# A change to a kernel

A Trainium2 kernel in raw Bass. Each change is traced through the code before it is run; then its result is given, and at the end why.

## The inputs

From the reference program:

~~~python
kernel_name = 'mk_decoder_preln_d1_seqx_r8_22faf7'
~~~

The reference program's inputs, by name, type and shape:

~~~text
x: float32 [32, 64, 256]
ctx_2048: float32 [32, 64, 256]
mask_BxSx4224_bf0: bool [32, 64, 528]
L0_attn_W_xy: float32 [512, 256]
L0_attn_ig_w: float32 [16, 16, 16]
L0_attn_ig_b: float32 [16, 16]
L0_attn_ag_w: float32 [16, 16, 16]
L0_attn_ag_b: float32 [16, 16]
L0_attn_a_param: float32 [256]
L0_attn_conv_w: float32 [4, 256]
L0_attn_conv_b: float32 [256]
L0_attn_W_resid: float32 [256, 256]
L0_xattn_wq: float32 [256, 256]
L0_xattn_wk: float32 [256, 256]
L0_xattn_wv: float32 [256, 256]
L0_xattn_wo: float32 [256, 256]
L0_ffn_Wg: float32 [8, 256, 256]
L0_ffn_Wu: float32 [8, 256, 256]
L0_ffn_Wd: float32 [8, 256, 256]
L0_ffn_Wr: float32 [256, 8]
L0_ffn_temperature: float32 [1]
~~~

## The kernel

This version passes the check below. Parts that the changes do not touch are left out, as marked.

~~~python
from contextlib import ExitStack
import concourse.bass as bass
from concourse import mybir
ALU = mybir.AluOpType
ACT = mybir.ActivationFunctionType
AX = mybir.AxisListType
F32 = mybir.dt.float32
F32R = mybir.dt.float32r
P = 128
SEQ = 64
D = 256
C = D // P
BLK = 512
TPB = BLK // P
# ... lines 15 to 23 left out
class Tally:
    def __init__(self, sem, per_block, base=0):
        self.sem, self.per_block, self.base = sem, per_block, base
    def start(self, eng):
        eng.sem_inc(self.sem, self.base)
    def at(self, b, k):
# ... lines 30 to 36 stand in the diff
    E = w_experts.shape[0]
    WE = w_experts.shape[2]
    STEPS = NB
    PAIR = 2 * STEPS
# ... lines 41 to 46 stand in the diff
            return stack.enter_context(nc.sbuf_tensor(name, shape, dt))
        def sem(name):
            return stack.enter_context(nc.semaphore(name))
        def tally(name, per_block):
            return Tally(sem(name), per_block)
        def loop_tally(name, per_step):
            return Tally(sem(name), per_step, base=1)
        x_all = sb("x_all", [P, NT, D])
        x3t_hi = sb("x3t_hi", [P, C, tokens], F32R)
# ... lines 56 to 58 left out
        w_raw = sb("w_raw", [P, WE])
        w_hi = sb("w_hi", [P, 2, WE], F32R)
        w_lo = sb("w_lo", [P, 2, WE], F32R)
        w_xy_hi = sb("w_xy_hi", [P, C, 2 * D], F32R)
        w_xy_lo = sb("w_xy_lo", [P, C, 2 * D], F32R)
        w1 = sb("w1", [P, 2 * C * P + C * D])
        w_gates = w1[:, 0:2 * C * P].rearrange("p (g c n) -> p g c n", g=2, c=C)
        w_resid = w1[:, 2 * C * P:].rearrange("p (k n) -> p k n", k=C)
        w2 = sb("w2", [P, C * D + C * E])
        w_v = w2[:, 0:C * D].rearrange("p (k n) -> p k n", k=C)
        w_r = w2[:, C * D:].rearrange("p (k n) -> p k n", k=C)
# ... lines 70 to 77 stand in the diff
        sp = sb("sp", [P, 5, C])
        temp = sb("temp", [P, 1])
        inv_temp = sb("inv_temp", [P, 1])
        exponent = sb("exponent", [P, TPB])
        earlier = sb("earlier", [P, E, E])
# ... lines 83 to 88 left out
        h_lo = sb("h_lo", [P, 2, C, BLK], F32R)
        x1t_hi, x1t_lo, x2t_hi, x2t_lo = h_hi[:, 0], h_lo[:, 0], h_hi[:, 1], h_lo[:, 1]
        xr_pad = sb("xr_pad", [P, C, SPB, PADDED])
        gelu_y = sb("gelu_y", [P, C, BLK])
        xc = sb("xc", [P, C, BLK])
        sig = sb("sig", [P, 2, C, BLK])
        gated = sb("gated", [P, C, BLK])
        a = sb("a", [P, C, BLK])
        tnh = sb("tnh", [P, C, BLK])
# ... lines 98 to 114 stand in the diff
        gsum, none_in, fsum = (sb(n, [P, TPB]) for n in ("gsum", "none_in", "fsum"))
        above, equal = (probs_t[:, n, :, :].rearrange("p m q -> p (m q)").rearrange("p (t i j) -> p t i j", t=TPB, i=E)
# ... lines 117 to 119 left out
        banks = [stack.enter_context(nc.psum_tensor(f"bank{n}", [P, BLK], F32)) for n in range(8)]
        pT = banks[0:2]
        pA = banks[2:4]
        pB = banks[4:6]
        pS = banks[6:8]
        s_x0 = sem("x_block0_in")
        s_xrest = sem("x_rest_in")
        s_w1 = sem("w1_in")
# ... lines 128 to 141 stand in the diff
        s_landed = sem("raw_weights_in")
        pool_passed = sem("pool_waits_passed")
# ... lines 144 to 150 left out
        tp_taken = tally("probs_t_taken", 2)
# ... lines 152 to 161 left out
        multsq_done = tally("multsq_done", C)
        sqrt_done = tally("sqrt_done", C)
# ... lines 164 to 177 stand in the diff
        exp_done = tally("exp_done", 2)
        sum_done = tally("sum_done", 2)
        pv_done = tally("pv_done", 2)
        x2_done = tally("x2_done", TPB)
        router_done = tally("router_done", 1)
        logits_done = tally("logits_done", 1)
        route_step = tally("route_step", 25)
        route_act = tally("route_act", 3)
        split3 = tally("x3_split", 2 * C)
        gu_done = loop_tally("gate_up_done", C)
        silu_done = loop_tally("silu_done", C)
        hraw_done = loop_tally("h_done", C)
# ... lines 190 to 194 left out
        wlo_done = loop_tally("w_lo_done", 1)
        QKO, EXPERT0 = 0, 1
# ... lines 197 to 204 left out
        block = stack.enter_context(nc.Block())
        @block.sync
# ... lines 207 to 225 stand in the diff
                    .then_inc(s_landed, 16)
            for b in range(NB):
                sp_eng.wait_ge(acc_done.sem, acc_done.at((E - 1) * STEPS + b, TPB))
                sp_eng.dma_start(out_tiles[:, TPB * b:TPB * b + TPB, :],
                                 x_all[:, TPB * b:TPB * b + TPB, :]).then_inc(s_out, 16)
            sp_eng.wait_ge(s_out, 16 * NB)
        @block.gpsimd
        def _(pool):
# ... lines 234 to 240 left out
            def split_landed(landing, n, hi, lo):
                pool.wait_ge(s_landed, landing * 16 + 16)
                pool.sem_inc(pool_passed, 1)
                pool.tensor_copy(hi, w_raw[:, 0:n]).then_inc(whi_done.sem, 1)
                pool.wait_ge(whi_done.sem, whi_done.at(landing, 1))
                pool.tensor_tensor(lo, w_raw[:, 0:n], hi.bitcast(F32), ALU.subtract).then_inc(wlo_done.sem, 1)
# ... lines 247 to 251 left out
            def input_gate(b):
                for c in range(C):
                    pool.wait_ge(conv_step.sem, conv_step.at(b, CW * (c + 1)))
                    pool.wait_ge(gate_taken.sem, gate_taken.at(b, 2 * c + 1))
                    if b > 0:
# ... lines 257 to 272 stand in the diff
                    pool.wait_ge(t_hi[2].sem, t_hi[2].at(b, c + 1))
                    pool.tensor_copy(x3t_hi[:, c, cols], x3t[:, c, :]).then_inc(split3.sem, 1)
                for c in range(C):
                    pool.wait_ge(split3.sem, split3.at(b, c + 1))
                    pool.tensor_tensor(x3t_lo[:, c, cols], x3t[:, c, :], x3t_hi[:, c, cols].bitcast(F32),
                                       ALU.subtract).then_inc(split3.sem, 1)
            def split_h(n, parity):
                for f in range(C):
                    pool.wait_ge(hraw_done.sem, hraw_done.at(n, f + 1))
                    pool.wait_ge(hhi_done.sem, hhi_done.at(n, f + 1))
                    pool.tensor_tensor(h_lo[:, parity, f, :], h_raw[parity][:, f, :],
                                       h_hi[:, parity, f, :].bitcast(F32), ALU.subtract).then_inc(hlo_done.sem, 1)
# ... lines 285 to 289 left out
            pool.memset(earlier[:], 1.0).then_inc(s_const, 1)
            pool.wait_ge(s_const, 3)
# ... lines 292 to 297 stand in the diff
                    inverse_deviation(0, 1)
                if i < NB:
# ... lines 300 to 303 left out
                    split_expert(0, 0)
                if i >= 2:
# ... lines 306 to 316 stand in the diff
                    inverse_deviation(2, i - 1)
            split_h(1, 1)
# ... lines 319 to 329 left out
        def _(act):
            for t in (silu_done, hhi_done):
                t.start(act)
            act.dma_start(vec[:], channel_vecs).then_inc(s_vec, 16)
            act.dma_start(temp[:], temperature.partition_broadcast(P)).then_inc(s_vec, 16)
            act.dma_start(w1[:], w_stage1).then_inc(s_w1, 16)
            act.dma_start(w2[:], w_stage2).then_inc(s_w2, 16)
# ... lines 337 to 339 left out
            act.activation(w_xy_hi[:].rearrange("p k n -> p (k n)"), w_raw[:, 0:C * 2 * D], ACT.Copy).then_inc(s_wxy_hi, 1)
            def copy_out(b, psum, dst, ready, k, taken):
                act.wait_ge(ready.sem, ready.at(b, k + 1))
                act.activation(dst, psum, ACT.Copy).then_inc(taken.sem, 1)
# ... lines 344 to 349 stand in the diff
                    act.wait_ge(conv_step.sem, conv_step.before(b))
                for c in range(C):
                    copy_out(b, pA[c][:].rearrange("p (s t) -> p s t", s=SPB), xr_pad[:, c, :, CW - 1:PADDED],
                             xr_done, c, xr_taken)
            def gelus(b):
                if b > 0:
                    act.wait_ge(scan_step.sem, scan_step.before(b))
# ... lines 357 to 359 left out
            def sigmoids(b, c):
                if b > 0:
                    act.wait_ge(gated_done.sem, gated_done.before(b))
# ... lines 363 to 366 left out
            def decays(b):
                act.wait_ge(s_setup, SETUP_STEPS)
                if b > 0:
                    act.wait_ge(scan_step.sem, scan_step.before(b))
# ... lines 371 to 381 left out
            def roots(b):
                for c in range(C):
# ... lines 384 to 391 stand in the diff
                    part = probs[SEQ * s:SEQ * s + SEQ, :, :, s, :]
                    act.activation(part, part, ACT.Exp, scale=SCALE).then_inc(exp_done.sem, 1)
            def take_tp(b):
                if b >= 2:
                    act.wait_ge(route_step.sem, route_step.before(b - 1))
                for n in range(2):
                    copy_out(b, pT[n][:].rearrange("p (t k q) -> p t k q", t=2, k=2),
                             probs_t[:, 2 * n:2 * n + 2, :, :], tp_done, n, tp_taken)
            def route_sigmoid(b):
                act.wait_ge(logits_done.sem, logits_done.at(b, 1))
                act.activation(inside[:], inside[:], ACT.Sigmoid).then_inc(route_act.sem, 1)
            def route_exponentials(b):
                act.wait_ge(route_step.sem, route_step.at(b, R_DIST))
                act.activation(golden[:], dist[:], ACT.Exp, scale=-10.0).then_inc(route_act.sem, 1)
                act.activation(fallback[:], dist[:], ACT.Exp, scale=-1.0 / 0.3).then_inc(route_act.sem, 1)
# ... lines 407 to 409 left out
            def round_h(n, parity):
                for f in range(C):
                    act.wait_ge(hraw_done.sem, hraw_done.at(n, f + 1))
                    act.activation(h_hi[:, parity, f, :], h_raw[parity][:, f, :], ACT.Copy).then_inc(hhi_done.sem, 1)
            take_t(0, 0, x1t_hi)
            take_xr(0)
            for i in range(NB + 1):
                if i < NB:
                    sigmoids(i, 0)
                if i >= 1:
# ... lines 420 to 429 stand in the diff
                else:
# ... lines 431 to 456 stand in the diff
                    take_xr(i + 1)
                if i >= 1:
                    exponentials(i - 1)
                if 2 <= i < NB:
                    route_exponentials(i - 2)
# ... lines 462 to 484 stand in the diff
                        silu(pair * PAIR + j, f, j % 2)
                    round_h(pair * PAIR + j, j % 2)
            for n in range((E - 2) * STEPS + LOOPED, E * STEPS):
                for f in range(C):
                    silu(n, f, n % 2)
                round_h(n, n % 2)
        @block.tensor
        def _(pe):
            for t in (gu_done, down_done):
                t.start(pe)
            def product(dst, lhs, rhs, done=None):
                for k in range(C):
                    last = pe.matmul(dst, lhs(k), rhs(k), start=(k == 0), stop=(k == C - 1))
                if done is not None:
                    last.then_inc(done.sem, 1)
            def split_product(dst, lhs_hi, lhs_lo, rhs_hi, rhs_lo, done=None):
                n = 0
                for k in range(C):
                    for p, q in ((lhs_hi, rhs_hi), (lhs_hi, rhs_lo), (lhs_lo, rhs_hi)):
                        last = pe.matmul(dst, p(k), q(k), start=(n == 0), stop=(n == 3 * C - 1))
                        n += 1
                if done is not None:
                    last.then_inc(done.sem, 1)
            def transposes(n, b):
                for c in range(C):
                    for t in range(TPB):
                        if c == 0:
                            pe.wait_ge(ln_done[n].sem, ln_done[n].at(b, t + 1))
                        last = pe.transpose(pT[c][:, P * t:P * t + P], xn[n][:, t, P * c:P * c + P], ident[:])
                    last.then_inc(t_done[n].sem, 1)
# ... lines 515 to 539 left out
            def resid(b):
                pe.wait_ge(scan_step.sem, scan_step.at(b, 4 * C))
                for t in range(TPB):
# ... lines 543 to 546 left out
                    dst = pA[t // 2][:, D * (t % 2):D * (t % 2) + D]
                    product(dst, lambda k: h[:, k, P * t:P * t + P], lambda k: w_resid[:, k, :],
                            resid_done if t % 2 else None)
            def queries(b):
                pe.wait_ge(t_lo[1].sem, t_lo[1].at(b, C))
                if b > 0:
                    pe.wait_ge(v_taken.sem, v_taken.before(b))
                for n in range(C):
                    cols = slice(P * n, P * n + P)
                    split_product(pB[n][:], lambda k: w_q_hi[:, k, cols], lambda k: w_q_lo[:, k, cols],
                                  lambda k: x2t_hi[:, k, :], lambda k: x2t_lo[:, k, :], q_done)
# ... lines 558 to 582 stand in the diff
                    pair = slice(P * t, P * t + P)
                    for m, key in enumerate((ctxt, knt)):
                        at = D * (t % 2) + P * m
                        for k in range(C):
                            last = pe.matmul(pS[t // 2][:, at:at + P], qt[:, k, pair], key[:, k, pair],
                                             start=(k == 0), stop=(k == C - 1))
                    if t % 2:
                        last.then_inc(score_done.sem, 1)
            def probs_transpose(b):
                pe.wait_ge(exp_done.sem, exp_done.at(b, 2))
                for t in range(TPB):
                    for m in range(2):
                        at = D * (t % 2) + P * m
                        last = pe.transpose(pT[t // 2][:, at:at + P],
                                            probs[:, t, m, :, :].rearrange("p s k -> p (s k)"), ident[:])
# ... lines 598 to 615 stand in the diff
            def gate_up(n, j, f):
                par, cols = (j // STEPS) % 2, slice(BLK * (j % STEPS), BLK * (j % STEPS) + BLK)
                for which in range(2):
                    def at(k):
                        start = (which * C + k) * D + P * f
                        return slice(start, start + P)
                    split_product(gu_banks(n, f)[which][:], lambda k: w_hi[:, par, at(k)], lambda k: w_lo[:, par, at(k)],
                                  lambda k: x3t_hi[:, k, cols], lambda k: x3t_lo[:, k, cols],
                                  gu_done if which else None)
            def gate_ups(n, j):
                for f in range(C):
                    pe.wait_ge(hraw_done.sem, hraw_done.at(n - 1, f + 1))
                    gate_up(n, j, f)
            def down(n, j):
                par = (j // STEPS) % 2
                pe.wait_ge(acc_done.sem, acc_done.before(n))
                pe.wait_ge(hlo_done.sem, hlo_done.at(n, C))
                for t in range(TPB):
                    def rows(f):
                        start = (2 * C + f) * D
                        return slice(start, start + D)
                    tile = slice(P * t, P * t + P)
                    split_product(down_bank(t // 2)[:, D * (t % 2):D * (t % 2) + D],
# ... lines 639 to 641 left out
            pe.wait_ge(s_ident, 2)
# ... lines 643 to 656 stand in the diff
                if i >= 1:
                    transposes(1, i - 1)
                if i < NB:
# ... lines 660 to 681 stand in the diff
                if i < NB:
                    resid(i)
# ... lines 684 to 703 stand in the diff
            transposes(2, NB - 1)
            router(NB - 1)
            gate_ups(2, 2)
            down(1, 1)
            pe.wait_ge(split3.sem, split3.at(NB - 1, 2 * C))
            gate_ups(3, 3)
            down(2, 2)
            with pe.Fori(0, E // 2 - 1) as pair:
                for j in range(LOOPED, LOOPED + PAIR):
                    if j % STEPS == 0:
                        pe.wait_ge(wlo_done.sem, wlo_done.at(pair * 2 + (EXPERT0 + j // STEPS), 1))
                    gate_ups(pair * PAIR + j, j)
                    down(pair * PAIR + (j - 1), j - 1)
            for n in range((E - 2) * STEPS + LOOPED, E * STEPS + 1):
                if n < E * STEPS:
                    if n % STEPS == 0:
                        pe.wait_ge(wlo_done.sem, wlo_done.at(EXPERT0 + n // STEPS, 1))
# ... lines 721 to 723 left out
        def _(dve):
            for t in (hraw_done, acc_done):
                t.start(dve)
            def layernorm(n, b):
                if b > 0:
                    dve.wait_ge(t_done[n].sem, t_done[n].before(b))
                if n:
                    dve.wait_ge((x1_done, x2_done)[n - 1].sem, (x1_done, x2_done)[n - 1].at(b, (2, TPB)[n - 1]))
# ... lines 732 to 739 left out
            def normalize(n, b):
                dve.wait_ge(ln_rstd[n].sem, ln_rstd[n].at(b, 1))
                for t in range(TPB):
                    dve.tensor_scalar(xn[n][:, t, :], x_all[:, TPB * b + t, :], mv[:, n, t, 0:1], rstd[:, n, t:t + 1],
                                      ALU.subtract, ALU.mult).then_inc(ln_done[n].sem, 1)
# ... lines 745 to 749 left out
            def conv(b):
                if b > 0:
                    dve.wait_ge(gate_done.sem, gate_done.before(b))
                if b > 0:
                    dve.wait_ge(gated_done.sem, gated_done.before(b))
# ... lines 755 to 772 left out
            def scan(b):
                if b > 0:
                    dve.wait_ge(resid_done.sem, resid_done.before(b))
# ... lines 776 to 794 left out
            def softmax_shift(b):
                def own(n, s):
                    return pS[n][SEQ * s:SEQ * s + SEQ, :].rearrange("p (t m s k) -> p t m s k", t=2, m=2, s=2)[:, :, :, s, :]
                for n in range(2):
                    dve.wait_ge(score_done.sem, score_done.at(b, n + 1))
# ... lines 800 to 802 left out
                for n in range(2):
                    for s in range(2):
                        dve.wait_ge(max_done.sem, max_done.at(b, 2 * n + s + 1))
                        rows = slice(SEQ * s, SEQ * s + SEQ)
                        for u in range(2):
                            t = 2 * n + u
                            ins = dve.tensor_scalar(probs[rows, t, :, s, :], own(n, s)[:, u, :, :],
                                                    smax[rows, t:t + 1], None, ALU.subtract)
                        ins.then_inc(sub_done.sem, 1)
            def softmax_sum(b):
                dve.wait_ge(exp_done.sem, exp_done.at(b, 2))
                dve.tensor_reduce(ssum[:], probs[:].rearrange("p t m s k -> p t (m s k)"), AX.X, ALU.add)\
# ... lines 815 to 820 stand in the diff
                    if t % 2 == 0:
                        dve.wait_ge(pv_done.sem, pv_done.at(b, t // 2 + 1))
                    tile = x_all[:, TPB * b + t, :]
                    dve.scalar_tensor_tensor(out=tile, in0=pS[t // 2][:, D * (t % 2):D * (t % 2) + D],
                                             scalar=sinv[:, t:t + 1], in1=tile, op0=ALU.mult, op1=ALU.add)\
                        .then_inc(x2_done.sem, 1)
            def route_logits(b):
                dve.wait_ge(router_done.sem, router_done.at(b, 1))
                dve.tensor_scalar(inside[:], pS[0][:, 0:TPB * E].rearrange("p (t e) -> p t e", t=TPB),
                                  inv_temp[:, 0:1], None, ALU.mult).then_inc(logits_done.sem, 1)
            def route_distance(b):
                dve.wait_ge(route_act.sem, route_act.at(b, 1))
                dve.tensor_scalar(zone[:], inside[:], GOLDEN_CENTER, None, ALU.subtract).then_inc(route_step.sem, 1)
                dve.wait_ge(route_step.sem, route_step.at(b, 1))
                dve.scalar_tensor_tensor(out=dist[:], in0=zone[:], scalar=-1.0, in1=zone[:], op0=ALU.mult,
                                         op1=ALU.max).then_inc(route_step.sem, 1)
                dve.wait_ge(route_step.sem, route_step.at(b, R_DIST))
                dve.tensor_scalar(zone[:], inside[:], GOLDEN_UPPER, None, ALU.is_le).then_inc(route_step.sem, 1)
                dve.wait_ge(route_step.sem, route_step.at(b, R_DIST + 1))
                dve.scalar_tensor_tensor(out=zone[:], in0=inside[:], scalar=GOLDEN_LOWER, in1=zone[:],
                                         op0=ALU.is_ge, op1=ALU.mult).then_inc(route_step.sem, 1)
            def spread(v):
                return v[:].unsqueeze(2).to_broadcast([P, TPB, E])
            def route_ranks(b):
                done = [R_DIST + 2]
                def step(ins):
                    done[0] += 1
                    ins.then_inc(route_step.sem, 1)
                    dve.wait_ge(route_step.sem, route_step.at(b, done[0]))
                fb_i = fallback[:].unsqueeze(3).to_broadcast([P, TPB, E, E])
                fb_j = fallback[:].unsqueeze(2).to_broadcast([P, TPB, E, E])
                dve.wait_ge(route_act.sem, route_act.at(b, 3))
                dve.wait_ge(route_step.sem, route_step.at(b, R_DIST + 2))
                step(dve.tensor_tensor(golden[:], golden[:], zone[:], ALU.mult))
                step(dve.tensor_reduce(gsum[:], golden[:], AX.X, ALU.add))
                step(dve.tensor_scalar(none_in[:], gsum[:], 1e-8, None, ALU.is_lt))
                step(dve.tensor_tensor(above, fb_j, fb_i, ALU.is_gt))
                step(dve.tensor_tensor(equal, fb_j, fb_i, ALU.is_equal))
                dve.wait_ge(s_const, 5)
                step(dve.tensor_tensor(equal, equal, earlier[:].unsqueeze(1).to_broadcast([P, TPB, E, E]), ALU.mult))
                step(dve.tensor_tensor(above, above, equal, ALU.add))
                step(dve.tensor_reduce(rank[:], above, AX.X, ALU.add))
                step(dve.scalar_tensor_tensor(out=fallback[:], in0=rank[:], scalar=2.0, in1=fallback[:],
                                              op0=ALU.is_lt, op1=ALU.mult))
                assert done[0] == R_RANKED
            def route_weights(b):
                done = [R_RANKED]
                def step(ins):
                    done[0] += 1
                    ins.then_inc(route_step.sem, 1)
                    dve.wait_ge(route_step.sem, route_step.at(b, done[0]))
                step(dve.tensor_reduce(fsum[:], fallback[:], AX.X, ALU.add))
                step(dve.tensor_scalar(fsum[:], fsum[:], 1e-8, None, ALU.max))
                step(dve.reciprocal(fsum[:], fsum[:]))
                step(dve.tensor_tensor(fsum[:], fsum[:], none_in[:], ALU.mult))
                step(dve.tensor_tensor(fallback[:], fallback[:], spread(fsum), ALU.mult))
                step(dve.tensor_scalar(none_in[:], none_in[:], -1.0, 1.0, ALU.mult, ALU.add))
                step(dve.tensor_tensor(golden[:], golden[:], spread(none_in), ALU.mult))
                step(dve.tensor_tensor(golden[:], golden[:], fallback[:], ALU.add))
                step(dve.tensor_reduce(gsum[:], golden[:], AX.X, ALU.add))
                step(dve.tensor_scalar(gsum[:], gsum[:], 1e-8, None, ALU.max))
                step(dve.reciprocal(gsum[:], gsum[:]))
                step(dve.tensor_tensor(combine[:, TPB * b:TPB * b + TPB, :], golden[:], spread(gsum), ALU.mult))
                assert done[0] == route_step.per_block
            def gated_up(n, f, parity):
                dve.wait_ge(silu_done.sem, silu_done.at(n, f + 1))
                dve.wait_ge(gu_done.sem, gu_done.at(n, f + 1))
                dve.tensor_tensor(h_raw[parity][:, f, :], gu_banks(n, f)[1][:], silu_g[:, parity, f, :], ALU.mult)\
                    .then_inc(hraw_done.sem, 1)
            def gated_ups(n, parity):
                dve.wait_ge(hlo_done.sem, hlo_done.before(n - 1))
                for f in range(C):
                    gated_up(n, f, parity)
            def accumulate(n, e, blk):
                dve.wait_ge(acc_done.sem, acc_done.before(n))
                for t in range(TPB):
                    if t % 2 == 0:
                        dve.wait_ge(down_done.sem, down_done.at(n, t // 2 + 1))
                    at = TPB * blk + t
                    weight = combine[:, at, e:e + 1] if isinstance(e, int) else combine[:, at, bass.ds(e, 1)]
                    dve.scalar_tensor_tensor(out=x_all[:, at, :], in0=down_bank(t // 2)[:, D * (t % 2):D * (t % 2) + D],
                                             scalar=weight, in1=x_all[:, at, :], op0=ALU.mult, op1=ALU.add)\
                        .then_inc(acc_done.sem, 1)
# ... lines 904 to 915 left out
            dve.tensor_tensor(w_xy_lo[:].rearrange("p k n -> p (k n)"), w_raw[:, 0:C * 2 * D],
                              w_xy_hi[:].rearrange("p k n -> p (k n)").bitcast(F32), ALU.subtract).then_inc(s_wxy_lo, 1)
# ... lines 918 to 936 left out
            for i in range(NB + 1):
                if i < NB - 1:
                    if i == 0:
# ... lines 940 to 950 stand in the diff
                    multiplier_squared(i)
                if 0 < i < NB - 1:
# ... lines 953 to 966 stand in the diff
                    rest_of_t(0, i + 1, x1t_hi, x1t_lo)
                if 3 <= i < NB:
                    route_ranks(i - 3)
# ... lines 970 to 975 stand in the diff
                    conv(i + 1)
# ... lines 977 to 979 left out
                else:
                    gated_up(0, 1, 0)
                if i >= 1:
                    softmax_sum(i - 1)
# ... lines 984 to 1005 stand in the diff
                    gated_ups(pair * PAIR + j, j % 2)
                    accumulate(pair * PAIR + (j - 1), pair * 2 + (j - 1) // STEPS, (j - 1) % STEPS)
            for n in range((E - 2) * STEPS + LOOPED, E * STEPS + 1):
                if n < E * STEPS:
                    gated_ups(n, n % 2)
                accumulate(n - 1, (n - 1) // STEPS, (n - 1) % STEPS)
def lay_rows(w):
    return w.reshape(2, 128, -1).transpose(1, 0, 2)
def kernel(**inputs):
# ... lines 1015 to 1018 left out
    B, S, d = v["x"].shape
    tokens = B * S
    def block_diagonal(w):
        out = np.zeros((2, 8, 16, 8, 16), w.dtype)
        for n in range(8):
            out[:, n, :, n, :] = w.reshape(2, 8, 16, 16)[:, n]
        return out.reshape(2, 128, 128).transpose(1, 0, 2)
    def flat(*parts):
        return np.ascontiguousarray(np.concatenate([p.reshape(128, -1) for p in parts], axis=1))
    def channels(a):
        return a.reshape(2, 128).T.reshape(128, 2, 1)
# ... lines 1030 to 1036 stand in the diff
    experts = np.stack([v["L0_ffn_Wg"], v["L0_ffn_Wu"], v["L0_ffn_Wd"]], axis=1)
    experts = experts.reshape(experts.shape[0], 3, 2, 128, 256).transpose(0, 3, 1, 2, 4)
# ... lines 1039 to 1044 stand in the diff
        "w_stage1": w_stage1,
        "w_stage2": w_stage2,
        "channel_vecs": vecs,
        "w_experts": np.ascontiguousarray(experts).reshape(experts.shape[0], 128, -1),
        "temperature": np.ascontiguousarray(v["L0_ffn_temperature"]),
# ... lines 1050 to 1056 left out
~~~

## The check

Each version is built for the chip and then run in the instruction-level simulator with its race detector on. The run must end, and the outputs must be finite and agree with the reference within bounds. A version can fail by a data race, a semaphore race, a deadlock, NaN or inf, wrong values, a read of memory that it has not written, or a refusal by the build. The simulator fills memory that was never written with NaN and refuses most reads of bytes that still belong to an earlier tile.

## Change 1, to the kernel above

~~~diff
--- before.py
+++ after.py
@@ -30,7 +30,7 @@
         return b * self.per_block + (k + self.base)
     def before(self, b):
         return self.at(b, 0)
-def decoder_kernel(nc, x, ctx_t, w_xy_d, w_qko_d, w_stage1, w_stage2, channel_vecs, w_experts, temperature, out):
+def decoder_kernel(nc, x, ctx, ctx_t, w_xy_d, w_qko_d, w_stage1, w_stage2, channel_vecs, w_experts, temperature, out):
     tokens = x.shape[0]
     NB = tokens // BLK
     NT = tokens // P
@@ -41,6 +41,7 @@
     EARLY = 2
     LOOPED = 4
     x_tiles = x.rearrange("(t p) d -> p t d", p=P)
+    ctx_tiles = ctx.rearrange("(t p) d -> p t d", p=P)
     out_tiles = out.rearrange("(t p) d -> p t d", p=P)
     with ExitStack() as stack:
         def sb(name, shape, dt=F32):
@@ -70,8 +71,8 @@
         (w_q_hi, w_k_hi, w_o_hi), (w_q_lo, w_k_lo, w_o_lo) = (
             [w[:, 1, C * D * n:C * D * (n + 1)].rearrange("p (k n) -> p k n", k=C) for n in range(3)]
             for w in (w_hi, w_lo))
-        w_vo_hi = sb("w_vo_hi", [P, C, D], F32R)
-        w_vo_lo = sb("w_vo_lo", [P, C, D], F32R)
+        w_v_hi = sb("w_v_hi", [P, C, D], F32R)
+        w_v_lo = sb("w_v_lo", [P, C, D], F32R)
         vec = sb("vec", [P, C, 8])
         decay = sb("decay", [P, C])
         neg_decay = sb("neg_decay", [P, C])
@@ -98,17 +99,17 @@
         mult = sb("mult", [P, C, BLK])
         h = sb("h", [P, C, BLK])
         ctxt = sb("ctxt", [P, C, BLK])
-        ctxt_hi = sb("ctxt_hi", [P, C, BLK], F32R)
-        ctxt_lo = sb("ctxt_lo", [P, C, BLK], F32R)
+        v_ctx = sb("v_ctx", [P, TPB, D])
         qt = sb("qt", [P, C, BLK])
         knt = sb("knt", [P, C, BLK])
-        v_ctx = sb("v_ctx", [P, TPB, D])
         v_new = sb("v_new", [P, TPB, D])
         smax = sb("smax", [P, TPB])
         ssum = sb("ssum", [P, TPB])
         sinv = sb("sinv", [P, TPB])
         probs = sb("probs", [P, TPB, 2, 2, SEQ])
         probs_t = sb("probs_t", [P, TPB, 2, P])
+        ot_hi = sb("ot_hi", [P, C, BLK], F32R)
+        ot_lo = sb("ot_lo", [P, C, BLK], F32R)
         x3t = sb("x3t", [P, C, BLK])
         inside, dist, zone, golden, fallback, rank = (sb(n, [P, TPB, E]) for n in (
             "inside", "dist", "zone", "golden", "fallback", "rank"))
@@ -128,14 +129,14 @@
         s_w2 = sem("w2_in")
         s_vec = sem("vec_in")
         s_out = sem("out_written")
-        s_ctx = sem("ctx_in")
+        s_ctxt = sem("ctx_t_in")
+        s_ctx = sem("ctx_rows_in")
         s_ident = sem("ident_ready")
         s_const = sem("const_ready")
         s_sp_act = sem("softplus_act")
         s_setup = sem("dve_setup")
-        s_wvo = sem("wvo_ready")
-        s_wvo_hi = sem("wvo_hi")
-        s_wvo_lo = sem("wvo_lo")
+        s_wv_hi = sem("w_v_hi_ready")
+        s_wv_lo = sem("w_v_lo_ready")
         s_wxy_in = sem("raw_w_xy_in")
         s_wxy_hi = sem("w_xy_hi")
         s_wxy_lo = sem("w_xy_lo")
@@ -164,14 +165,15 @@
         scan_step = tally("scan_step", 4 * C)
         resid_done = tally("resid_done", 2)
         x1_done = tally("x1_done", 2)
-        ctx_hi = tally("ctx_hi", C)
-        ctx_lo = tally("ctx_lo", C)
+        o_done = tally("o_done", C)
+        o_hi = tally("o_hi", C)
+        o_lo = tally("o_lo", C)
         q_done = tally("q_done", C)
         q_taken = tally("q_taken", C)
         k_done = tally("k_done", C)
         k_taken = tally("k_taken", C)
-        v_done = tally("v_done", 4)
-        v_taken = tally("v_taken", 4)
+        v_done = tally("v_done", 2)
+        v_taken = tally("v_taken", 2)
         score_done = tally("score_done", 2)
         max_done = tally("max_done", 4)
         sub_done = tally("sub_done", 4)
@@ -207,19 +209,18 @@
         def _(sp_eng):
             sp_eng.dma_start(x_all[:, 0:TPB, :], x_tiles[:, 0:TPB, :]).then_inc(s_x0, 16)
             sp_eng.dma_start(w_raw[:, 0:C * 2 * D], w_xy_d).then_inc(s_wxy_in, 16)
-            sp_eng.dma_start(ctxt[:], ctx_t[0]).then_inc(s_ctx, 16)
             sp_eng.dma_start(x_all[:, TPB:, :], x_tiles[:, TPB:, :]).then_inc(s_xrest, 16)
             sp_eng.wait_ge(s_wxy_lo, 1)
             sp_eng.dma_start(w_raw[:], w_qko_d).then_inc(s_landed, 16)
+            sp_eng.dma_start(ctxt[:], ctx_t[0]).then_inc(s_ctxt, 16)
+            sp_eng.dma_start(v_ctx[:], ctx_tiles[:, 0:TPB, :]).then_inc(s_ctx, 16)
             sp_eng.wait_ge(wlo_done.sem, wlo_done.before(EXPERT0))
-            sp_eng.wait_ge(s_wvo, C)
             sp_eng.dma_start(w_raw[:], w_experts[0]).then_inc(s_landed, 16)
             for b in range(1, NB):
-                if b > 0:
-                    sp_eng.wait_ge(ctx_lo.sem, ctx_lo.before(b))
-                if b > 0:
-                    sp_eng.wait_ge(score_done.sem, score_done.before(b))
-                sp_eng.dma_start(ctxt[:], ctx_t[b]).then_inc(s_ctx, 16)
+                sp_eng.wait_ge(score_done.sem, score_done.before(b))
+                sp_eng.dma_start(ctxt[:], ctx_t[b]).then_inc(s_ctxt, 16)
+                sp_eng.wait_ge(o_done.sem, o_done.before(b))
+                sp_eng.dma_start(v_ctx[:], ctx_tiles[:, TPB * b:TPB * b + TPB, :]).then_inc(s_ctx, 16)
             with sp_eng.Fori(1, E) as e:
                 sp_eng.wait_ge(wlo_done.sem, wlo_done.before(EXPERT0 + e))
                 sp_eng.dma_start(w_raw[:], w_experts[bass.ds(e, 1)].rearrange("o p n -> (o p) n"))\
@@ -257,16 +258,6 @@
                         pool.wait_ge(scan_step.sem, scan_step.before(b))
                     pool.tensor_tensor(gated[:, c, :], xc[:, c, :], sig[:, 0, c, :], ALU.mult)\
                         .then_inc(gated_done.sem, 1)
-            def split_ctx(b):
-                pool.wait_ge(s_ctx, 16 * b + 16)
-                if b > 0:
-                    pool.wait_ge(v_done.sem, v_done.at(b - 1, 2))
-                for c in range(C):
-                    pool.tensor_copy(ctxt_hi[:, c, :], ctxt[:, c, :]).then_inc(ctx_hi.sem, 1)
-                for c in range(C):
-                    pool.wait_ge(ctx_hi.sem, ctx_hi.at(b, c + 1))
-                    pool.tensor_tensor(ctxt_lo[:, c, :], ctxt[:, c, :], ctxt_hi[:, c, :].bitcast(F32),
-                                       ALU.subtract).then_inc(ctx_lo.sem, 1)
             def split_x3(b):
                 cols = slice(BLK * b, BLK * b + BLK)
                 for c in range(C):
@@ -292,6 +283,10 @@
             pool.affine_select(out=earlier[:], in_=earlier[:], compare_op=ALU.is_gt, fill=0.0, base=0,
                                pattern=[[1, E], [-1, E]], channel_multiplier=0).then_inc(s_const, 1)
             pool.memset(probs[:], 0.0).then_inc(s_const, 1)
+            pool.wait_ge(s_w2, 16)
+            pool.tensor_copy(w_v_hi[:], w_v[:]).then_inc(s_wv_hi, 1)
+            pool.wait_ge(s_wv_hi, 1)
+            pool.tensor_tensor(w_v_lo[:], w_v[:], w_v_hi[:].bitcast(F32), ALU.subtract).then_inc(s_wv_lo, 1)
             split_landed(QKO, WE, w_hi[:, 1, :], w_lo[:, 1, :])
             for i in range(NB + 1):
                 if i == 0:
@@ -306,11 +301,10 @@
                     split_x3(i - 2)
                 if i < NB:
                     inverse_deviation(1, i)
-                    split_ctx(i)
                 if i == NB:
                     pool.wait_ge(q_done.sem, q_done.at(NB - 1, C))
                     pool.wait_ge(k_done.sem, k_done.at(NB - 1, C))
-                    pool.wait_ge(v_done.sem, v_done.at(NB - 1, 2))
+                    pool.wait_ge(pv_done.sem, pv_done.at(NB - 1, 2))
                     split_expert(1, 1)
                     split_h(0, 0)
                 if i >= 1:
@@ -344,6 +338,10 @@
             def take_t(n, b, dst):
                 for c in range(C):
                     copy_out(b, pT[c][:], dst[:, c, :], t_done[n], c, t_hi[n])
+            def take_x3t(b):
+                if b > 0:
+                    act.wait_ge(split3.sem, split3.before(b))
+                take_t(2, b, x3t)
             def take_xr(b):
                 act.wait_ge(s_const, 2)
                 if b > 0:
@@ -384,8 +382,10 @@
                     act.wait_ge(multsq_done.sem, multsq_done.at(b, c + 1))
                     act.activation(mult[:, c, :], tnh[:, c, :], ACT.Sqrt).then_inc(sqrt_done.sem, 1)
             def take_v(b, n):
-                copy_out(b, pB[n % 2][:].rearrange("p (t d) -> p t d", t=2),
-                         (v_ctx, v_new)[n // 2][:, 2 * (n % 2):2 * (n % 2) + 2, :], v_done, n, v_taken)
+                copy_out(b, pB[n][:].rearrange("p (t d) -> p t d", t=2), v_new[:, 2 * n:2 * n + 2, :], v_done, n, v_taken)
+            def take_o(b):
+                for c in range(C):
+                    copy_out(b, pS[c][:], ot_hi[:, c, :], o_done, c, o_hi)
             def exponentials(b):
                 for s in range(2):
                     act.wait_ge(sub_done.sem, sub_done.at(b, 4))
@@ -420,10 +420,6 @@
                     take_t(1, i - 1, x2t_hi)
                 if i < NB:
                     sigmoids(i, 1)
-                if i == 0:
-                    for k in range(C):
-                        act.wait_ge(s_wvo, k + 1)
-                        act.activation(w_vo_hi[:, k, :], pS[k][:, 0:D], ACT.Copy).then_inc(s_wvo_hi, 1)
                 if i < NB:
                     decays(i)
                     tanhs(i)
@@ -431,26 +427,23 @@
                     silu(0, 0, 0)
                 if i == 0:
                     take_t(0, 1, x1t_hi)
-                if i >= 2:
-                    if i > 2:
-                        act.wait_ge(split3.sem, split3.before(i - 2))
-                    take_t(2, i - 2, x3t)
+                if 2 <= i < NB:
+                    take_x3t(i - 2)
                 if i < NB:
                     roots(i)
                     gelus(i)
                 if i >= 1:
                     for n in range(C):
                         copy_out(i - 1, pB[n][:], qt[:, n, :], q_done, n, q_taken)
-                if i == NB:
-                    route_sigmoid(NB - 2)
-                    route_exponentials(NB - 2)
                 if 0 < i < NB - 1:
                     take_t(0, i + 1, x1t_hi)
                 if i >= 1:
                     for n in range(C):
                         copy_out(i - 1, pS[n][:], knt[:, n, :], k_done, n, k_taken)
+                if i == NB:
+                    take_x3t(NB - 2)
+                if i >= 1:
                     take_v(i - 1, 0)
-                    take_v(i - 1, 1)
                 if 2 <= i < NB:
                     route_sigmoid(i - 2)
                 if i < NB - 1:
@@ -462,23 +455,26 @@
                 if i == NB:
                     silu(0, 1, 0)
                 if i >= 1:
-                    take_v(i - 1, 2)
                     take_tp(i - 1)
-                    take_v(i - 1, 3)
-            round_h(0, 0)
+                    take_v(i - 1, 1)
+                if i == NB:
+                    round_h(0, 0)
+                if i >= 1:
+                    take_o(i - 1)
             silu(1, 0, 1)
             silu(1, 1, 1)
+            route_sigmoid(NB - 2)
             round_h(1, 1)
-            act.wait_ge(split3.sem, split3.before(NB - 1))
-            take_t(2, NB - 1, x3t)
+            take_x3t(NB - 1)
+            route_exponentials(NB - 2)
             silu(2, 0, 0)
             silu(2, 1, 0)
             round_h(2, 0)
-            route_sigmoid(NB - 1)
-            route_exponentials(NB - 1)
             silu(3, 0, 1)
             silu(3, 1, 1)
+            route_sigmoid(NB - 1)
             round_h(3, 1)
+            route_exponentials(NB - 1)
             with act.Fori(0, E // 2 - 1) as pair:
                 for j in range(LOOPED, LOOPED + PAIR):
                     for f in range(C):
@@ -558,25 +554,20 @@
             def keys(b):
                 if b > 0:
                     pe.wait_ge(x2_done.sem, x2_done.before(b))
-                    pe.wait_ge(logits_done.sem, logits_done.before(b))
+                    if b > 1:
+                        pe.wait_ge(logits_done.sem, logits_done.before(b - 1))
                 for n in range(C):
                     cols = slice(P * n, P * n + P)
                     split_product(pS[n][:], lambda k: w_k_hi[:, k, cols], lambda k: w_k_lo[:, k, cols],
                                   lambda k: x2t_hi[:, k, :], lambda k: x2t_lo[:, k, :], k_done)
             def values(b, n):
-                if n < 2:
-                    pe.wait_ge(ctx_lo.sem, ctx_lo.at(b, C))
-                    pe.wait_ge(q_taken.sem, q_taken.at(b, n + 1))
-                    hi, lo, w, wl = ctxt_hi, ctxt_lo, w_o_hi, w_o_lo
-                else:
-                    pe.wait_ge(v_taken.sem, v_taken.at(b, n - 1))
-                    hi, lo, w, wl = x2t_hi, x2t_lo, w_vo_hi, w_vo_lo
+                pe.wait_ge(q_taken.sem, q_taken.at(b, n + 1))
                 for u in range(2):
-                    t = 2 * (n % 2) + u
-                    tile = slice(P * t, P * t + P)
-                    split_product(pB[n % 2][:, D * u:D * u + D], lambda k: hi[:, k, tile], lambda k: lo[:, k, tile],
-                                  lambda k: w[:, k, :], lambda k: wl[:, k, :], v_done if u else None)
+                    tile = slice(P * (2 * n + u), P * (2 * n + u) + P)
+                    split_product(pB[n][:, D * u:D * u + D], lambda k: x2t_hi[:, k, tile], lambda k: x2t_lo[:, k, tile],
+                                  lambda k: w_v_hi[:, k, :], lambda k: w_v_lo[:, k, :], v_done if u else None)
             def scores(b):
+                pe.wait_ge(s_ctxt, 16 * b + 16)
                 pe.wait_ge(q_taken.sem, q_taken.at(b, C))
                 pe.wait_ge(k_taken.sem, k_taken.at(b, C))
                 for t in range(TPB):
@@ -598,18 +589,32 @@
                     if t % 2:
                         last.then_inc(tp_done.sem, 1)
             def attend(b):
+                pe.wait_ge(s_ctx, 16 * b + 16)
                 pe.wait_ge(sub_done.sem, sub_done.at(b, 4))
-                pe.wait_ge(v_taken.sem, v_taken.at(b, 4))
+                pe.wait_ge(v_taken.sem, v_taken.at(b, 2))
+                if b == NB - 1:
+                    pe.wait_ge(logits_done.sem, logits_done.at(NB - 2, 1))
+                for c in range(C):
+                    for t in range(TPB):
+                        if c == 0:
+                            pe.wait_ge(tp_taken.sem, tp_taken.at(b, t // 2 + 1))
+                        for m, v in enumerate((v_ctx, v_new)):
+                            last = pe.matmul(pS[c][:, P * t:P * t + P], v[:, t, P * c:P * c + P], probs_t[:, t, m, :],
+                                             start=(m == 0), stop=(m == 1))
+                    last.then_inc(o_done.sem, 1)
+            def project(b):
+                pe.wait_ge(o_lo.sem, o_lo.at(b, C))
                 for t in range(TPB):
-                    pe.wait_ge(tp_taken.sem, tp_taken.at(b, t // 2 + 1))
-                    dst = pS[t // 2][:, D * (t % 2):D * (t % 2) + D]
-                    for m, v in enumerate((v_ctx, v_new)):
-                        last = pe.matmul(dst, probs_t[:, t, m, :], v[:, t, :], start=(m == 0), stop=(m == 1))
-                    if t % 2:
-                        last.then_inc(pv_done.sem, 1)
+                    tile = slice(P * t, P * t + P)
+                    split_product(pS[t // 2][:, D * (t % 2):D * (t % 2) + D], lambda k: ot_hi[:, k, tile],
+                                  lambda k: ot_lo[:, k, tile], lambda k: w_o_hi[:, k, :], lambda k: w_o_lo[:, k, :],
+                                  pv_done if t % 2 else None)
             def router(b):
                 pe.wait_ge(t_hi[2].sem, t_hi[2].at(b, C))
-                pe.wait_ge(x2_done.sem, x2_done.at(b, TPB))
+                if b == NB - 2:
+                    pe.wait_ge(sub_done.sem, sub_done.at(NB - 1, 4))
+                else:
+                    pe.wait_ge(x2_done.sem, x2_done.at(b, TPB))
                 for t in range(TPB):
                     product(pS[0][:, E * t:E * t + E], lambda k: x3t[:, k, P * t:P * t + P], lambda k: w_r[:, k, :],
                             router_done if t == TPB - 1 else None)
@@ -643,14 +648,6 @@
             transposes(0, 0)
             pe.wait_ge(s_wxy_lo, 1)
             xr(0)
-            pe.wait_ge(s_w2, 16)
-            pe.wait_ge(s_landed, 16)
-            for k in range(C):
-                for j in range(C):
-                    last = pe.matmul(pS[k][:, 0:D], w_v[:, j, P * k:P * k + P],
-                                     w_raw[:, (2 * C + j) * D:(2 * C + j + 1) * D],
-                                     start=(j == 0), stop=(j == C - 1))
-                last.then_inc(s_wvo, 1)
             pe.wait_ge(s_w1, 16)
             gates(0, 0)
             for i in range(NB + 1):
@@ -660,22 +657,24 @@
                     gates(i, 1)
                 if i < NB:
                     y(i)
-                if i >= 2:
+                if 2 <= i < NB:
                     pe.wait_ge(t_lo[1].sem, t_lo[1].at(i - 1, C))
                     transposes(2, i - 2)
-                if i >= 1:
-                    if i == 1:
-                        pe.wait_ge(wlo_done.sem, wlo_done.at(QKO, 1))
-                        pe.wait_ge(s_wvo_lo, C)
+                if i == 1:
+                    pe.wait_ge(wlo_done.sem, wlo_done.at(QKO, 1))
+                    pe.wait_ge(s_wv_lo, 1)
+                if i >= 1:
                     queries(i - 1)
-                if i >= 2:
+                if 2 <= i < NB:
                     router(i - 2)
                 if i < NB - 1:
                     transposes(0, i + 1)
                 if i >= 1:
                     keys(i - 1)
+                if i == NB:
+                    transposes(2, NB - 2)
+                if i >= 1:
                     values(i - 1, 0)
-                    values(i - 1, 1)
                     scores(i - 1)
                 if i < NB - 1:
                     xr(i + 1)
@@ -684,20 +683,22 @@
                 else:
                     pe.wait_ge(hraw_done.sem, hraw_done.at(0, 1))
                     gate_up(0, 0, 1)
-                if i >= 1:
-                    values(i - 1, 2)
+                    router(NB - 2)
+                if i >= 1:
                     probs_transpose(i - 1)
-                    values(i - 1, 3)
+                    values(i - 1, 1)
+                    attend(i - 1)
                 if i < NB - 1:
                     gates(i + 1, 0)
                 elif i == NB - 1:
                     pe.wait_ge(wlo_done.sem, wlo_done.at(EXPERT0, 1))
                     pe.wait_ge(x1_done.sem, x1_done.at(NB - 1, 2))
                     gate_up(0, 0, 0)
-                if i >= 1:
-                    attend(i - 1)
-            pe.wait_ge(hraw_done.sem, hraw_done.at(0, C))
-            gate_up(1, 1, 0)
+                else:
+                    pe.wait_ge(hraw_done.sem, hraw_done.at(0, C))
+                    gate_up(1, 1, 0)
+                if i >= 1:
+                    project(i - 1)
             down(0, 0)
             pe.wait_ge(hraw_done.sem, hraw_done.at(1, 1))
             gate_up(1, 1, 1)
@@ -815,6 +816,11 @@
                     .then_inc(sum_done.sem, 1)
                 dve.wait_ge(sum_done.sem, sum_done.at(b, 1))
                 dve.reciprocal(sinv[:], ssum[:]).then_inc(sum_done.sem, 1)
+            def rest_of_o(b):
+                for c in range(C):
+                    dve.wait_ge(o_hi.sem, o_hi.at(b, c + 1))
+                    dve.tensor_tensor(ot_lo[:, c, :], pS[c][:], ot_hi[:, c, :].bitcast(F32), ALU.subtract)\
+                        .then_inc(o_lo.sem, 1)
             def x2(b):
                 dve.wait_ge(sum_done.sem, sum_done.at(b, 2))
                 for t in range(TPB):
@@ -940,11 +946,6 @@
                         dve.wait_ge(s_xrest, 16)
                     layernorm(0, i + 1)
                 if i == 0:
-                    for k in range(C):
-                        dve.wait_ge(s_wvo_hi, k + 1)
-                        dve.tensor_tensor(w_vo_lo[:, k, :], pS[k][:, 0:D], w_vo_hi[:, k, :].bitcast(F32),
-                                          ALU.subtract).then_inc(s_wvo_lo, 1)
-                if i == 0:
                     normalize(0, i + 1)
                     rest_of_t(0, i + 1, x1t_hi, x1t_lo)
                 if i < NB:
@@ -953,14 +954,11 @@
                     normalize(0, i + 1)
                 if i == NB:
                     gated_up(0, 0, 0)
-                if i >= 2:
+                if 2 <= i < NB:
                     route_logits(i - 2)
                 if i == NB:
                     route_ranks(NB - 3)
                     route_weights(NB - 3)
-                    route_distance(NB - 2)
-                    route_ranks(NB - 2)
-                    route_weights(NB - 2)
                 if i < NB:
                     scan(i)
                 if 0 < i < NB - 1:
@@ -970,6 +968,8 @@
                     route_weights(i - 3)
                 if i >= 1:
                     softmax_shift(i - 1)
+                if i == NB:
+                    route_logits(NB - 2)
                 if 2 <= i < NB:
                     route_distance(i - 2)
                 if i < NB - 1:
@@ -984,22 +984,28 @@
                 if i < NB:
                     normalize(1, i)
                 if i >= 1:
+                    rest_of_o(i - 1)
+                if i == NB:
+                    gated_up(1, 0, 1)
+                if i >= 1:
                     x2(i - 1)
                     layernorm(2, i - 1)
                 if i < NB:
                     rest_of_t(1, i, x2t_hi, x2t_lo)
                 if i >= 1:
                     normalize(2, i - 1)
-            gated_up(1, 0, 1)
             accumulate(0, 0, 0)
             gated_up(1, 1, 1)
-            route_logits(NB - 1)
+            route_distance(NB - 2)
+            route_ranks(NB - 2)
             gated_ups(2, 0)
             accumulate(1, 0, 1)
+            route_weights(NB - 2)
+            route_logits(NB - 1)
+            gated_ups(3, 1)
+            accumulate(2, 0, 2)
             route_distance(NB - 1)
             route_ranks(NB - 1)
-            gated_ups(3, 1)
-            accumulate(2, 0, 2)
             route_weights(NB - 1)
             with dve.Fori(0, E // 2 - 1) as pair:
                 for j in range(LOOPED, LOOPED + PAIR):
@@ -1030,7 +1036,7 @@
     w_stage1 = flat(block_diagonal(v["L0_attn_ig_w"]),
                     block_diagonal(v["L0_attn_ag_w"]), lay_rows(v["L0_attn_W_resid"].T))
     w_qko = flat(*(lay_rows(v[n].T) for n in ("L0_xattn_wq", "L0_xattn_wk", "L0_xattn_wo")))
-    w_stage2 = flat(lay_rows(v["L0_xattn_wv"]), lay_rows(v["L0_ffn_Wr"]))
+    w_stage2 = flat(lay_rows(v["L0_xattn_wv"].T), lay_rows(v["L0_ffn_Wr"]))
     vecs = np.ascontiguousarray(np.concatenate(
         [channels(v["L0_attn_conv_w"][i]) for i in range(4)]
         + [channels(v[n]) for n in ("L0_attn_conv_b", "L0_attn_ig_b", "L0_attn_ag_b", "L0_attn_a_param")], axis=2))
@@ -1039,6 +1045,7 @@
     ctx_t = v["ctx_2048"].reshape(tokens // BLK, BLK, 2, 128).transpose(0, 3, 2, 1)
     arrays = {
         "x": np.ascontiguousarray(v["x"].reshape(tokens, d)),
+        "ctx": np.ascontiguousarray(v["ctx_2048"].reshape(tokens, d)),
         "ctx_t": np.ascontiguousarray(ctx_t),
         "w_xy": flat(lay_rows(v["L0_attn_W_xy"].T)),
         "w_qko": w_qko,
~~~

### Trace

1. Hunks in order.
 - Signature gains `ctx`; `ctx_tiles` view of it.
 - `w_vo_hi/lo` become `w_v_hi/lo`, same shapes. `ctxt_hi/lo` go; `ot_hi/ot_lo` [P, C, BLK] F32R come. `v_ctx` is now filled by DMA.
 - Semaphores: `s_wvo*` go; `s_ctxt`, `s_ctx`, `s_wv_hi`, `s_wv_lo` come. Tallies: `o_done`, `o_hi`, `o_lo` are C each; `v_done`, `v_taken` go from 4 to 2.
 - Sync queue: separate loads of `ctxt` and `v_ctx`, waiting on `score_done` and `o_done`.
 - Pool: `split_ctx` goes; a split of `w_v` comes; the wait before `split_expert(1, 1)` is now on `pv_done`.
 - Scalar: `take_x3t`, `take_o`, shorter `take_v`, reordered tail.
 - PE: `keys` waits on `logits_done.before(b - 1)` only if `b > 1`; `values`, `attend`, `router` rewritten and `project` added; block NB-2's transposes and router move later within trip NB.
 - Vector: `rest_of_o`; routing of block NB-2 moves to the tail.
 - Host: `w_stage2` holds the transposed `wv`; `ctx` is added.

2. NB. The tail takes n = 2 and 3 in expert 0, `LOOPED = 4`, and the loop tests `j % STEPS == 0` to change weights. Input `ctx_2048` over BLK 512 gives NB = 4, so i runs 0 to 4.

3. Space. `w_v_hi/lo` are 2 KiB each per partition, as `w_vo_hi/lo` were; `ot_hi/lo` replace `ctxt_hi/lo` at 4 KiB each. Growth is nil.

4. Does `w_raw` lose a needed wait with `s_wvo`? PE was its extra reader, and those matmuls are gone. `wlo_done.before(EXPERT0)` covers the pool's reads. Closed.

5. `w_v` split: `pool.wait_ge(s_w2, 16)`, then the copy, `wait_ge(s_wv_hi, 1)`, and the subtract. PE waits `s_wv_lo, 1` at i = 1, before the first `values`. Both operands are in SBUF, legal for GpSimd.

6. Context loads. `ctxt` for b waits `score_done.before(b)`, which is 2b, so all scores of b-1 are complete. `v_ctx` for b waits `o_done.before(b)`, so `attend(b-1)` is complete. PE waits `16 * b + 16` on each semaphore, and each semaphore has one load in flight at a time. Full multiples of 16 are what the Trainium skill's DMA page asks for.

7. pS within one block. `keys` fills it; `scores` waits `k_taken` for both banks; `attend` waits `sub_done.at(b, 4)`; `project` waits `o_lo.at(b, C)`, and each `o_lo` follows its `o_hi`, so both readers of pS have finished. `x2` reads after `pv_done`, and the next `keys` waits `x2_done.before(b)`. This chain holds.

8. pS[0] has another user, the router. Can `keys(b)` overwrite logits not yet read? The PE order in a trip with 2 <= i < NB is `queries(i - 1)`, `router(i - 2)`, `transposes(0, i + 1)` if i < 3, `keys(i - 1)`.
 - With b = i-1, `router(b - 1)` comes directly before `keys(b)`. The old `logits_done.before(b)` is the value b: logits 0 to b-1 read.
 - The new wait is `if b > 1: ... logits_done.before(b - 1)`, the value b-1: only logits 0 to b-2 read.

9. Trip i = 2 by hand. `router(0)` writes `pS[0][:, 0:TPB * E]` and raises `router_done` to 1. `route_logits(0)` on the vector engine waits for that and reads the same columns, raising `logits_done` to 1. `keys(1)` has b = 1: it waits `x2_done.before(1)` = 4, already met because `router(0)` waited for the same value, then skips the logits wait. Its first product writes all 512 columns of pS[0].

10. Does another wait order the read first? `transposes(0, 3)` stands between and waits `ln_done[0]`, raised by `normalize(0, 3)`. In the vector loop that call stands under the branch `if 0 < i < NB - 1`, before `if 2 <= i < NB: route_logits(i - 2)`. Reaching `ln_done` therefore says nothing of the later read. `transposes` is printed whole and has no other wait. `queries` comes before `router`, so its `t_lo` and `v_taken` waits cannot cover a later read. The suspicion stands.

11. Trip i = 3. There are no `transposes(0, 4)`. `router(1)` is followed at once by `keys(2)`, whose wait is `logits_done` >= 1, that is, logits 0. `route_logits(1)` makes it 2 and is not awaited. This is the same fault with nothing in between.

12. Trip i = 4. `router(2)` moved after `scores(3)`, so `keys(3)` with `before(2)` = 2 (logits 0 and 1) is exactly right there; `before(3)` would wait on logits that come later on the same queue. The index suits only this trip. `router(2)` waits `sub_done.at(3, 4)` and `attend(3)` waits `logits_done.at(2, 1)`: closed.

13. Deadlock in trip 4? Pool waits `pv_done(3)` before `split_h(0, 0)`. `project(3)` needs `o_lo` and, ahead of it, `hraw_done.at(0, C)`, from `gated_up(0, 1, 0)` after `silu(0, 1, 0)`, which precedes `take_tp(3)`. None of these needs the pool wait. `gated_up(1, 0, 1)` needs `silu(1, 0, 1)`, after `take_o(3)`, whose `attend(3)` is issued first. No cycle.

14. `probs_t` as routing scratch: `route_ranks(2)` comes after `rest_of_o(3)`, hence after `attend(3)`. `take_tp(3)` waits for block 1's 25 route steps, done in trip 4 before `softmax_shift(3)`. Closed. The bank choice of `gu_banks` and `down_bank` is left out.

15. Weighing. The host transposition matches the direct value product, and no cycle or unwritten read appears. The fault is the PE write of pS[0] by `keys(1)` and `keys(2)`, unordered with the vector engine's read in `route_logits(0)` and `route_logits(1)`. The Trainium skill's PSUM page says such a pair in one bank and quadrant is not arbitrated and can raise a collision. A race detector would be expected to report it in trip 2, ahead of any comparison of values.

Verdict before the run: it fails with a data race (chance of passing: 4 in 100).

### Result

The version failed with a data race.

~~~text
PsumBankConflict: PSUM bank conflict (core 0): DVE READ(bank6) and the earlier PE WRITE(bank6) both use PSUM bank 6, partitions 0-31, and nothing orders them: the earlier instruction is PE instruction #294 and engine DVE is only synchronized with PE instructions through #280.
Prior Instruction I-1353 :  PE Matmult out=[dt.float32@bank6_set:[[512, 128], [1, 512]]] in=[dt.float32r@h_hi_set+1536:[[2048, 128], [1, 512]], dt.float32r@w_lo_set+2304:[[3072, 128], [1, 128]]] start_tensor_calc=False stop_tensor_calc=True tile_size=(128, 128) tile_position=(0, 0)  update:S[k_done]++1
Current Instruction I-3190 : DVE TensorScalarPtr wait:S[router_done]>=1 out=[dt.float32@inside_set:[[32, 128], [1, 32]]] in=[dt.float32@bank6_set:[[512, 128], [1, 32]], dt.float32@inv_temp_set:[[1, 128], [1, 1]]] op0=AluOpType.mult reverse0=False op1=AluOpType.bypass reverse1=False apply_transpose=False is_tensor_scalar_addr=False is_scalar_tensor_tensor=False is_tensor_tensor_scan=False negate_second_output=False  update:S[logits_done]++1
~~~

## Trying a fix

Steps 8 to 11 found this: the k_done matmul of keys writes bank6, which is pS[0], unordered with the TensorScalarPtr of route_logits raising logits_done. The wait must count b for keys(1) and keys(2); by step 12, only keys(NB - 1) needs b - 1.

~~~diff
--- before.py
+++ after.py
@@ -555,6 +555,5 @@
                 if b > 0:
                     pe.wait_ge(x2_done.sem, x2_done.before(b))
-                    if b > 1:
-                        pe.wait_ge(logits_done.sem, logits_done.before(b - 1))
+                    pe.wait_ge(logits_done.sem, logits_done.before(b if b < NB - 1 else b - 1))
                 for n in range(C):
                     cols = slice(P * n, P * n + P)
~~~

keys(1), keys(2) and keys(3) now wait for logits_done at 1, 2 and 2, so each follows every router read already issued. The first two waits stood at the same places before the change and each awaits a router issued earlier, so no deadlock should arise. The remaining risk is a second fault in the reordered expert tail, where the bank choices of gu_banks and down_bank are not printed. Chance of passing: 88 in 100.

The patched version passed the check.

The pass confirms the counts 1, 2 and 2 in the simulator; the patched version was not run on a chip. The patch cures the fault and adds no order beyond it: the late router of block NB - 2 stays. The overlap of keys(1) and keys(2) with the reads of logits, which it removes, was the fault itself. The same wait could stand in the trip loop before `keys(i - 1)`. The runs did not test the two counts apart.

## Why change 1 failed

The Trainium skill's PSUM page gives the rule: accesses by two engines to one bank and quadrant must be ordered. Before the change, `before(b)` in `keys` supplied that order for every block. It cannot serve b = 3 any more: `router(2)` now follows `keys(3)`, so a wait for 3 would hang PE.

The fault would stand on a chip as well: nothing arbitrates the bank, and the read can collide or return key products as logits (not run).

The trace in hindsight. The trace's verdict was right, and by the real cause. Steps 8 to 10 decided it: the lowered count, the skipped wait at b = 1, and the test that `transposes(0, 3)` depends only on a `normalize` placed before `route_logits(0)`. The wait for `router_done` at 1 in the message places the pair in trip 2. Step 11's second pair was never reported by a run, and the patched version orders it by waiting for 2.

Step 1 has two slips. The first is "`s_ctxt`, `s_ctx`, `s_wv_hi`, `s_wv_lo` come". The name `s_ctx` stood before as `sem("ctx_in")`. The second is "routing of block NB-2 moves to the tail": `route_logits(NB - 2)` stays in trip NB, after `softmax_shift(i - 1)`, and only the rest of that block's routing goes to the tail. Step 8 has one slip: "`router(b - 1)` comes directly before `keys(b)`" is not so in trip 2, where `transposes(0, 3)` stands between them, as step 10 says.

Step 2's NB = 4 is inferred from the name `ctx_2048`; the line that sets `tokens` uses the input shape. Step 14 left the bank helpers open. The patched version, which differs only in `keys`, ran to its end, which agrees with step 13's finding of no cycle, and shows no bank fault in the simulator.

To carry over. When a consumer's instruction moves later in only the last trip of a loop, check that a wait count lowered for that trip is not lowered in the others. Compute the awaited value for every block against the accesses by other engines that must precede the next write of that bank or buffer.
